# PE filler matmuls, a ScalarE/VectorE split of the first-block transpose copies, and a reordered attention-to-stage-1 hand-over

A Trainium2 kernel in raw Bass for eight cores, reviewed for correctness before it was run.

## The reference

~~~python
import numpy as np
import jax
import jax.numpy as jnp
def _softmax(x, axis=-1):
    return jax.nn.softmax(x, axis=axis)
def _gelu(x):
    return jax.nn.gelu(x, approximate=True)
def _silu(x):
    return jax.nn.silu(x)
def _sigmoid(x):
    return jax.nn.sigmoid(x)
def _layernorm(x, axis=-1, eps=1e-5):
    m = jnp.mean(x, axis=axis, keepdims=True)
    v = jnp.var(x, axis=axis, keepdims=True)
    return (x - m) / jnp.sqrt(v + eps)
def _scatter_add(tgt, idx, src, axis=0):
    return tgt.at[idx].add(src)
def _segment_sum(src, seg, n):
    return jax.ops.segment_sum(src, seg, n)
kernel_name = 'mk_seq_postln_d1_jaxref_1024_1a40e1'
def setup_inputs(seed: int = 0):
    np.random.seed(seed)
    _w = jnp.asarray
    def _L0_attn_setup():
        import jax, jax.numpy as jnp
        import numpy as np
        import math
        B, N, E, D = (4, 8192, 1024, 64)
        key = jax.random.key(seed)
        kx, kq, kk, kv, ko = jax.random.split(key, 5)
        x = jax.random.normal(kx, (B, N, E), dtype=jnp.float32)
        wq = jnp.sign(jax.random.normal(kq, (D, E), dtype=jnp.float32)) / math.sqrt(E)
        wk = jnp.sign(jax.random.normal(kk, (D, E), dtype=jnp.float32)) / math.sqrt(E)
        wv = jnp.sign(jax.random.normal(kv, (D, E), dtype=jnp.float32)) / math.sqrt(E)
        wo = jnp.sign(jax.random.normal(ko, (E, D), dtype=jnp.float32)) / math.sqrt(D)
        return {'x': x, 'wq': wq, 'wk': wk, 'wv': wv, 'wo': wo}
    _L0_attn_in = _L0_attn_setup()
    def _L0_ffn_setup():
        import jax, jax.numpy as jnp
        import numpy as np
        D_IN, D_HID = (1024, 4096)
        def _ternary(key, shape):
            return jax.random.randint(key, shape, -1, 2).astype(jnp.float32)
        def _tlin(x, w, s):
            return jnp.einsum('bsi,oi->bso', x, w) * s
        key = jax.random.key(seed)
        ks = jax.random.split(key, 12)
        inv = lambda fan: 1.0 / np.sqrt(fan).astype(np.float32)
        return {'x': jax.random.normal(ks[0], (4, 2048, D_IN), dtype=jnp.float32), 'w1_w': _ternary(ks[1], (D_HID, D_IN)), 'w1_s': jax.random.uniform(ks[2], (D_HID,), dtype=jnp.float32) * inv(D_IN), 'w2_w': _ternary(ks[3], (D_HID, D_IN)), 'w2_s': jax.random.uniform(ks[4], (D_HID,), dtype=jnp.float32) * inv(D_IN), 'h1_w': _ternary(ks[5], (D_HID, D_HID)), 'h1_s': jax.random.uniform(ks[6], (D_HID,), dtype=jnp.float32) * inv(D_HID), 'h2_w': _ternary(ks[7], (D_HID, D_HID)), 'h2_s': jax.random.uniform(ks[8], (D_HID,), dtype=jnp.float32) * inv(D_HID), 'w3_w': _ternary(ks[9], (D_IN, D_HID)), 'w3_s': jax.random.uniform(ks[10], (D_IN,), dtype=jnp.float32) * inv(D_HID)}
    _L0_ffn_in = _L0_ffn_setup()
    _d = {
        "L0_attn_x": _L0_attn_in["x"],
        "L0_attn_wq": _L0_attn_in["wq"],
        "L0_attn_wk": _L0_attn_in["wk"],
        "L0_attn_wv": _L0_attn_in["wv"],
        "L0_attn_wo": _L0_attn_in["wo"],
        "L0_ffn_w1_w": _L0_ffn_in["w1_w"],
        "L0_ffn_w1_s": _L0_ffn_in["w1_s"],
        "L0_ffn_w2_w": _L0_ffn_in["w2_w"],
        "L0_ffn_w2_s": _L0_ffn_in["w2_s"],
        "L0_ffn_h1_w": _L0_ffn_in["h1_w"],
        "L0_ffn_h1_s": _L0_ffn_in["h1_s"],
        "L0_ffn_h2_w": _L0_ffn_in["h2_w"],
        "L0_ffn_h2_s": _L0_ffn_in["h2_s"],
        "L0_ffn_w3_w": _L0_ffn_in["w3_w"],
        "L0_ffn_w3_s": _L0_ffn_in["w3_s"],
    }
    _x0 = _d["L0_attn_x"]
    _d["L0_attn_x"] = jax.random.normal(jax.random.fold_in(jax.random.key(seed), 1), (1, 16384, 1024), dtype=_x0.dtype)
    del _x0
    return _d
def reference(L0_attn_x, L0_attn_wq, L0_attn_wk, L0_attn_wv, L0_attn_wo, L0_ffn_w1_w, L0_ffn_w1_s, L0_ffn_w2_w, L0_ffn_w2_s, L0_ffn_h1_w, L0_ffn_h1_s, L0_ffn_h2_w, L0_ffn_h2_s, L0_ffn_w3_w, L0_ffn_w3_s):
    def _L0_attn_ref(x, wq, wk, wv, wo):
        import jax, jax.numpy as jnp
        import numpy as np
        import math
        B, N, E, D = (4, 8192, 1024, 64)
        Q = jnp.einsum('bne,de->bnd', x, wq)
        K = jnp.einsum('bne,de->bnd', x, wk)
        V = jnp.einsum('bne,de->bnd', x, wv)
        energy = jnp.einsum('bnd,bne->bde', K, V)
        context = jnp.einsum('bnd,bde->bne', Q, energy)
        context = context * jnp.asarray(math.sqrt(3.0 / D), dtype=context.dtype)
        out = jnp.einsum('bnd,ed->bne', context, wo)
        return out
    def _L0_ffn_ref(x, w1_w, w1_s, w2_w, w2_s, h1_w, h1_s, h2_w, h2_s, w3_w, w3_s):
        import jax, jax.numpy as jnp
        import numpy as np
        D_IN, D_HID = (1024, 4096)
        def _ternary(key, shape):
            return jax.random.randint(key, shape, -1, 2).astype(jnp.float32)
        def _tlin(x, w, s):
            return jnp.einsum('bsi,oi->bso', x, w) * s
        h = jax.nn.silu(_tlin(x, w1_w, w1_s)) * _tlin(x, w2_w, w2_s)
        h = jax.nn.gelu(_tlin(h, h1_w, h1_s), approximate=False)
        h = jax.nn.gelu(_tlin(h, h2_w, h2_s), approximate=False)
        return _tlin(h, w3_w, w3_s)
    x = L0_attn_x
    x = _layernorm(x + _L0_attn_ref(x, L0_attn_wq, L0_attn_wk, L0_attn_wv, L0_attn_wo), axis=-1)
    x = _layernorm(x + _L0_ffn_ref(x, L0_ffn_w1_w, L0_ffn_w1_s, L0_ffn_w2_w, L0_ffn_w2_s, L0_ffn_h1_w, L0_ffn_h1_s, L0_ffn_h2_w, L0_ffn_h2_s, L0_ffn_w3_w, L0_ffn_w3_s), axis=-1)
    return x
~~~

## The kernel before

This version passed the check below.

Parts that the change does not touch are left out, as marked.

~~~python
import math
import numpy as np
import concourse.bass as bass
import concourse.mybir as mybir
from concourse.bass_utils import run_bass_kernel_spmd
from contextlib import ExitStack
F32 = mybir.dt.float32
BF16 = mybir.dt.bfloat16
AF = mybir.ActivationFunctionType
ALU = mybir.AluOpType
NTOK = 16384
E = 1024
EC = E // 128
D = 64
H = 4096
HC = H // 128
OWN = 2048
NG = NTOK // 512
HALF = 1024
CH = 2048
NS = 2
NB = 5
CTX_SCALE = math.sqrt(3.0 / D)
EPS = 1e-5
PER_HALF = 176
FIRST = [(m % 4, m // 4) for m in range(8)]
TURNS = (0, 3, 1, 2, 4, 7, 5, 6)
W3PAIR = (2, 0, 1, 3)
W3BEGIN = (3, 1, 2, 0)
PRODUCTS = ((6, 0), (0, 1), (5, -1), (1, 2), (3, 3), (4, -2), (2, 4))
J1, J3, J2, J4, J6, J5, J7 = range(7)
UNIT = 7 * 512
# ... lines 33 to 35 left out
SLOT = [slot_of(n % PER_HALF) for n in range(2 * PER_HALF)]
BEFORE = [max([p for p in range(n) if SLOT[p] == SLOT[n]], default=-1)
          for n in range(2 * PER_HALF)]
LOADS = [SLOT[:n + 1].count(SLOT[n]) for n in range(2 * PER_HALF)]
_CACHE = {}
def build():
    nc = bass.Bass("TRN2", target_bir_lowering=False, dynamic_dma_scratch_size=2048)
    def din(name, shape):
        return nc.dram_tensor(name, shape, F32, kind="ExternalInput").ap()
    xg = din("xg", [NG, 128, 4096])
    xn = din("xn", [OWN, E])
    kqv = din("kqv", [128, EC * 192])
    wot = din("wot", [D, E])
    w12 = din("w12", [32, 128, CH])
# ... lines 50 to 54 left out
    y = nc.dram_tensor("y", [OWN, E], F32, kind="ExternalOutput").ap()
    x1s = nc.dram_tensor("x1s", [OWN, E], F32).ap()
    x1t = nc.dram_tensor("x1t", [128, EC * HALF], BF16).ap()
    ctx = ExitStack()
    EE = ctx.enter_context
    def sb(name, shape, dt):
        return EE(nc.sbuf_tensor(name, shape, dt))
    def sem(name):
        return EE(nc.semaphore(name))
    def sems(name, n):
        return [sem(f"{name}{i}") for i in range(n)]
    R0 = sb("R0", [128, 4 * 8192], BF16)
    R1 = sb("R1", [128, 2 * 8192], BF16)
    S = sb("S", [128, 40960], BF16)
    WST = sb("WST", [128, NS * CH], F32)
    WR = sb("WR", [128, 3 * UNIT], BF16)
    T3 = sb("T3", [128, 1536], F32)
    SC = sb("SC", [128, 128], F32)
    IDB = sb("IDB", [128, 128], BF16)
    ETB = sb("ETB", [D, D], BF16)
    CST = sb("CST", [128, 1], F32)
    NM = sb("NM", [128, 33], F32)
    MM = sb("MM", [128, 32], F32)
    SSQ = sb("SSQ", [128, 33], F32)
    VAR = sb("VAR", [128, 32], F32)
    SD = sb("SD", [128, 32], F32)
    RS = sb("RS", [128, 32], F32)
    NMR = sb("NMR", [128, 32], F32)
    P = [EE(nc.psum_tensor(f"P{i}", [128, 1024], F32)) for i in range(4)]
    R0F = R0[:].bitcast(F32)
    R1F = R1[:].bitcast(F32)
    SF = S[:].bitcast(F32)
# ... lines 87 to 94 left out
    KQVB = S[:, 28672:30208]
    WOTB = S[0:D, 30720:31744]
    QTA = S[0:D, 33280:34304]
    QTB = S[0:D, 38912:39936]
    M2B = S[0:D, 39936:40960]
    X1T2v = S[:, 30720:38912].rearrange("p (c t) -> p c t", c=EC)
    def kvb(g, lo, hi):
        return S[:, 31744 + (g % 3) * 512 + lo:31744 + (g % 3) * 512 + hi]
    def qt(k):
        return QTA[:, k * 128:(k + 1) * 128] if k < 8 else QTB[:, (k - 8) * 128:(k - 7) * 128]
    X1T = R1[:, 0:8192]
    X1Tv = X1T.rearrange("p (c t) -> p c t", c=EC)
    def xz(u):
        return R1F[:, 4096 + (u % 3) * E:4096 + (u % 3 + 1) * E]
# ... lines 109 to 113 left out
    TS = T3[:, 0:1024]
    DUMP = T3[:].bitcast(BF16)[:, 2048:3072]
# ... lines 116 to 118 left out
    def kvp(g):
        return P[(g % 4) // 2][:, (g % 2) * 512:(g % 2) * 512 + 512]
    def pt(b):
        return P[3][:, b * 512:(b + 1) * 512].bitcast(BF16)
    def r0(hi, g, ic, n=1):
        q = (2 * hi + g) * 8192 + ic * 512
        return R0[:, q:q + 512 * n]
    def r1(hi, ic, n=1):
        return R1[:, hi * 8192 + ic * 512:hi * 8192 + (ic + n) * 512]
    def asum_at(u, f, i, n=1):
        o = u * 10240 + f * 2048 + i * 512
        return S[:, o:o + 512 * n]
    s_id, s_eps = sem("s_id"), sem("s_eps")
    s_kql, s_wol, s_scl, s_s3l = sem("s_kql"), sem("s_wol"), sem("s_scl"), sem("s_s3l")
    s_kc = sem("s_kc")
    s_xl, s_xe, s_xc = sems("s_xl", 4), sems("s_xe", 4), sem("s_xc")
    s_kvq, s_kve, s_qt, s_qte, s_en, s_et = (sem("s_kvq"), sem("s_kve"), sem("s_qt"),
                                             sem("s_qte"), sem("s_en"), sem("s_et"))
    s_m2, s_m2a, s_m2b = sem("s_m2"), sem("s_m2a"), sem("s_m2b")
    s_xn, s_xns = sems("s_xn", 8), sem("s_xns")
    s_xzl, s_xzs = sems("s_xzl", 3), sems("s_xzs", 3)
    s_x1ts, s_x1tl, s_x1c = sem("s_x1ts"), sem("s_x1tl"), sem("s_x1c")
    s_att, s_sum, s_mm2, s_sq, s_var, s_sd, s_rs, s_nmr, s_x1b, s_ln, s_tp, s_te = (
        sem("s_att"), sem("s_sum"), sem("s_mm2"), sem("s_sq"), sem("s_var"), sem("s_sd"),
        sem("s_rs"), sem("s_nmr"), sem("s_x1b"), sem("s_ln"), sem("s_tp"), sem("s_te"))
    s_lna, s_yl = sem("s_lna"), sem("s_yl")
    s_nmb, s_ssb = sem("s_nmb"), sem("s_ssb")
    s_wl, s_cast = sems("s_wl", 4), sem("s_cast")
    s_m1, s_sil, s_hv = sem("s_m1"), sem("s_sil"), sem("s_hv")
    s_wc, s_wa, s_ws, s_sa = sem("s_wc"), sem("s_wa"), sem("s_ws"), sem("s_sa")
    s_un, s_pr = sem("s_un"), sem("s_pr")
    s_k1, s_k3, s_d1, s_d2, s_d3, s_d6, s_c, s_gel = (
        sem("s_k1"), sem("s_k3"), sem("s_d1"), sem("s_d2"), sem("s_d3"), sem("s_d6"),
        sem("s_c"), sem("s_gel"))
    s_w3, s_s3 = sem("s_w3"), sem("s_s3")
    WRF = WR[:].bitcast(F32)
    def wst(n):
        i = SLOT[n]
        return WST[:, i * CH:(i + 1) * CH] if i < 2 else WRF[:, (i - 2) * CH:(i - 1) * CH]
    def wr1(c):
        return WR[:, ((c + 3) % NB) * CH:((c + 3) % NB + 1) * CH]
    def wru(n, f, k=1):
        return WR[:, (n % 3) * UNIT + f * 512:(n % 3) * UNIT + (f + k) * 512]
    def stage1_part(h, m):
        return FIRST[m] if h == 0 and m < 8 else (m // 2, m % 2)
    def out_chunk(c):
        return c // 2 + 16 * (c % 2)
    def pair(m):
        return P[(m + 2) % 3]
    def bank(pi, j):
        b = (7 * pi + j + 6) % 8
        return P[b // 2][:, (b % 2) * 512:(b % 2) * 512 + 512]
    def chunk_done(h, c):
        return c + 5 if h == 0 and c < 4 else 64 * h + 2 * c + 2
    def wait_unit(eng, h, n):
# ... lines 174 to 178 left out
    with nc.Block() as block:
# ... lines 180 to 188 left out
        def _(s_):
# ... lines 190 to 198 left out
            def load_chunk(n):
# ... lines 200 to 202 left out
                if n < NS:
                    s_.wait_ge(s_kc, 2)
                elif c == 165 or c == 166:
                    s_.wait_ge(s_pr, 224 * (h + 1))
                else:
                    ph, pc = BEFORE[n] // PER_HALF, BEFORE[n] % PER_HALF
                    if pc < 32:
                        s_.wait_ge(s_cast, 48 * ph + pc + 1)
                    elif pc < 160:
                        s_.wait_ge(s_wc, 128 * ph + pc - 31)
                    else:
# ... lines 214 to 223 left out
            for g in range(4, NG):
                load_x(g)
            for t in range(4):
                load_xnat(t)
            load_chunk(0)
            load_xnat(4)
            load_xnat(5)
            load_chunk(1)
            load_xnat(6)
            load_xnat(7)
            for n in range(NS, 2 * PER_HALF):
                load_chunk(n)
            s_.wait_ge(s_ln, 16)
            s_.dma_start(out=y[OWN - 128:OWN, 0:512],
                         in_=xz(23)[:, 0:512]).then_inc(s_xzs[2], 16)
            for u in range(21, 24):
                s_.wait_ge(s_xzs[u % 3], 16 * (u // 3 + 1))
            s_.wait_ge(s_yl, 16)
        @block.tensor
        def _(t):
            def attn(k, dst):
                for e in range(2):
                    mm = t.matmul(dst[:, e * 512:(e + 1) * 512], qt(k),
                                  M2B[:, e * 512:(e + 1) * 512], start=True, stop=True)
                mm.then_inc(s_att, 1)
            def turn_first(j):
                k = TURNS[j]
                if j >= 2:
                    t.wait_ge(s_te, j - 1)
                if k % 4 == 3:
                    t.wait_ge(s_x1c, k // 4 + 1)
                else:
                    t.wait_ge(s_x1b, 3 * (k // 4) + k % 4 + 1)
                for c in range(EC):
                    tp = t.transpose(pt(j % 2)[:, c * 128:(c + 1) * 128],
                                     x1p(k)[:, c * 128:(c + 1) * 128], IDB[:])
                tp.then_inc(s_tp, 1)
            def turn(k):
                t.wait_ge(s_x1b, k - 1)
                for c in range(EC):
                    tp = t.transpose(pt(0)[:, c * 128:(c + 1) * 128],
                                     x1b(k)[:, c * 128:(c + 1) * 128], IDB[:])
                tp.then_inc(s_tp, 1)
            def energy(g):
                t.wait_ge(s_kve, g + 1)
                for i in range(4):
                    mm = t.matmul(P[2][0:D, 0:D], kvb(g, i * 128 + 64, i * 128 + 128),
                                  kvb(g, i * 128, i * 128 + 64),
                                  start=(g == 0 and i == 0), stop=(g == NG - 1 and i == 3))
                mm.then_inc(s_en, 1)
            def stage1(h):
                for m in range(64):
                    c, g = stage1_part(h, m)
                    M = 64 * h + m
                    if g == 0:
                        t.wait_ge(s_cast, 48 * h + c + 1)
                    if m >= 3:
                        t.wait_ge(s_hv, M - 2)
                    else:
                        t.wait_ge(s_sum, ((4, 7, 8), (21, 22, 23))[h][m])
                    if m == 0 and h == 0:
                        t.wait_ge(s_te, 4)
                    if m == 4 and h == 0:
                        t.wait_ge(s_te, 8)
                    if m == 0 and h == 1:
                        t.wait_ge(s_x1tl, 16)
                    W = wr1(c)
                    ps = pair(m)
                    for w in range(2):
                        for e in range(EC):
                            mm = t.matmul(ps[:, w * 512:(w + 1) * 512],
                                          W[:, w * 1024 + e * 128:w * 1024 + (e + 1) * 128],
                                          X1T[:, e * HALF + g * 512:e * HALF + g * 512 + 512],
                                          start=(e == 0), stop=(e == EC - 1))
                        if w == 0 and h == 0 and 8 <= m < 40:
                            k = 8 + (m - 8) // 4
                            if m % 4 == 0:
                                t.wait_ge(s_te, k)
                                attn(k, P[3])
                            if m % 4 == 3:
                                turn(k)
                    mm.then_inc(s_m1, 1)
                    if h == 0 and (m == 2 or m == 3):
                        turn_first(2 * m)
                        turn_first(2 * m + 1)
            def wait_bank(h, pi, j):
                Q = 32 * h + pi
                if pi == 0 and j < 2:
                    if h == 0:
                        t.wait_ge(s_te, 16)
                    else:
                        t.wait_ge(s_sum, 24)
                elif pi == 0:
                    t.wait_ge(s_hv, 64 * h + (62, 62, 63, 63, 64)[j - 2])
                elif j == 0:
                    if pi == 1:
                        t.wait_ge(s_hv, 64 * h + 64)
                    else:
                        t.wait_ge(s_gel, 4 * (Q - 1))
                elif j - 1 == J1:
                    t.wait_ge(s_k1, Q)
                elif j - 1 == J3:
                    t.wait_ge(s_k3, Q)
                elif j - 1 == J2:
                    t.wait_ge(s_d1, Q)
                elif j - 1 == J4:
                    t.wait_ge(s_gel, 4 * Q - 3)
                elif j - 1 == J6:
                    t.wait_ge(s_gel, 4 * Q - 2)
                else:
                    t.wait_ge(s_gel, 4 * Q - 1)
            def operand(st, f, ic):
                if f == -1:
                    return r1(0, ic) if st else r0(0, 0, ic)
                if f == -2:
                    return r1(1, ic) if st else r0(1, 1, ic)
                return asum_at(ic // 4, f, ic % 4)
# ... lines 341 to 362 left out
            def last(h):
# ... lines 364 to 370 left out
                Q = 32 * (h + 1)
# ... lines 372 to 390 left out
                        for e in range(2):
                            product(tile, ic, e)
                t.wait_ge(s_cast, 48 * h + 48)
                for tile in range(4):
                    for ic in range(28, HC):
                        for e in range(2):
                            mm = product(tile, ic, e)
                    mm.then_inc(s_w3, 1)
                for tile in range(4, 8):
                    t.wait_ge(s_sum, 16 + 8 * h + tile - 3)
                    if h == 1 and tile == 7:
                        for e in range(2):
                            for ic in range(HC):
                                mm = product(tile, ic, e)
                            mm.then_inc(s_w3, 1)
                    else:
                        for ic in range(HC):
                            for e in range(2):
                                mm = product(tile, ic, e)
                        mm.then_inc(s_w3, 1)
            t.wait_ge(s_kc, 1)
            for g in range(NG):
                if g >= 4:
                    t.wait_ge(s_kve, g - 3)
                if g == NG - 1:
                    for c in range(EC):
                        if c % 2 == 0:
                            t.wait_ge(s_xc, g + c // 2 + 1)
                        for i in range(4):
                            mm = t.matmul(kvp(g)[:, i * 128:(i + 1) * 128],
                                          xbf(g, c * 512 + i * 128, c * 512 + i * 128 + 128),
                                          KQVB[:, c * 192:c * 192 + 128],
                                          start=(c == 0 and i == 0),
                                          stop=(c == EC - 1 and i == 3))
                    mm.then_inc(s_kvq, 1)
                    energy(g - 1)
                    break
                t.wait_ge(s_xc, g + 1)
                for i in range(4):
                    for c in range(EC):
                        mm = t.matmul(kvp(g)[:, i * 128:(i + 1) * 128],
                                      xbf(g, c * 512 + i * 128, c * 512 + i * 128 + 128),
                                      KQVB[:, c * 192:c * 192 + 128],
                                      start=(c == 0), stop=(c == EC - 1))
                if g < 4:
                    if g >= 1:
                        t.wait_ge(s_qte, g)
                    for c in range(EC):
                        mq = t.matmul(P[2][0:D, 512:1024], KQVB[:, c * 192 + 128:c * 192 + 192],
                                      xbf(g, c * 512, c * 512 + 512),
                                      start=(c == 0), stop=(c == EC - 1))
                    mm.then_inc(s_kvq, 1)
                    mq.then_inc(s_qt, 1)
                else:
                    mm.then_inc(s_kvq, 1)
                if g >= 1:
                    energy(g - 1)
            energy(NG - 1)
            t.wait_ge(s_et, 1)
            t.wait_ge(s_kc, 2)
            for e in range(2):
                t.matmul(P[3][0:D, e * 512:(e + 1) * 512], ETB[:],
                         WOTB[:, e * 512:(e + 1) * 512],
                         start=True, stop=True).then_inc(s_m2, 1)
            t.wait_ge(s_qte, 4)
            t.wait_ge(s_m2a, 1)
            t.wait_ge(s_m2b, 1)
            t.wait_ge(s_id, 2)
            for k in range(3):
                attn(k, pair(k))
            for k in range(3, 6):
                t.wait_ge(s_sum, k - 2)
                attn(k, pair(k))
            t.wait_ge(s_sum, 5)
            attn(6, P[0])
            for j in range(4):
                turn_first(j)
            t.wait_ge(s_sum, 6)
            attn(7, P[1])
            for h in range(2):
                stage1(h)
                hidden(h, 0)
                hidden(h, 1)
                last(h)
        @block.scalar
        def _(s):
            def square(k, z, dump):
                s.wait_ge(s_sum, k + 1)
                s.activation(dump, z, AF.Square, bias=0.0, scale=1.0,
                             accum_out=SSQ[:, k:k + 1]).then_inc(s_sq, 1)
            def root(k, n=1):
                s.wait_ge(s_var, (k + 4) // 4 if n == 4 else k - 5)
                s.activation(SD[:, k:k + n], VAR[:, k:k + n], AF.Sqrt, bias=CST[:, 0:1],
                             scale=1.0).then_inc(s_sd, 1)
            def put_first(j):
                k = TURNS[j]
                s.wait_ge(s_tp, j + 1)
                s.copy(X1Tv[:, :, k * 128:(k + 1) * 128],
                       pt(j % 2).rearrange("p (c t) -> p c t", c=EC)).then_inc(s_te, 1)
            def put_x1t2(k):
                s.wait_ge(s_tp, k + 1)
                s.copy(X1T2v[:, :, (k - 8) * 128:(k - 7) * 128],
                       pt(0).rearrange("p (c t) -> p c t", c=EC)).then_inc(s_te, 1)
            def load_xz(u):
                if u >= 3:
                    s.wait_ge(s_xzs[u % 3], 16 * (u // 3))
                if u == 8:
                    s.wait_ge(s_xns, 128)
                src = xn[HALF + u * 128:HALF + (u + 1) * 128, :] if u < 8 else \
                    x1s[(u - 8) * 128:(u - 7) * 128, :]
                s.dma_start(out=xz(u), in_=src).then_inc(s_xzl[u % 3], 16)
            def prep(k):
                u = k - 8
                put_x1t2(k)
                s.wait_ge(s_sum, k + 1)
                s.dma_start(out=x1s[k * 128:(k + 1) * 128, :],
                            in_=xz(u)).then_inc(s_xzs[u % 3], 16)
                if u + 2 < 8:
                    load_xz(u + 2)
                if k == 15:
                    s.wait_ge(s_te, 16)
                    s.dma_start(out=x1t, in_=S[:, 30720:38912]).then_inc(s_x1ts, 16)
            def final(h, tile):
                k = 16 + 8 * h + tile
                u = 8 + 8 * h + tile
                square(k, xz(u), x1b(tile))
                root(k)
                s.wait_ge(s_ln, 8 * h + tile + 1)
                s.dma_start(out=y[(u - 8) * 128:(u - 7) * 128, :],
                            in_=xz(u)).then_inc(s_xzs[u % 3], 16)
                if tile < 6:
                    load_xz(u + 2)
            def final_halves():
                k, u = 31, 23
                for e in range(2):
                    s.wait_ge(s_sum, k + 1 + e)
                    s.activation(x1b(e)[:, 0:512], xz(u)[:, e * 512:(e + 1) * 512], AF.Square,
                                 bias=0.0, scale=1.0,
                                 accum_out=SSQ[:, k + e:k + e + 1]).then_inc(s_sq, 1)
                root(k)
                s.wait_ge(s_nmr, k - 5)
                s.activation(xz(u)[:, 512:1024], xz(u)[:, 512:1024], AF.Identity,
                             bias=NMR[:, k:k + 1], scale=RS[:, k:k + 1]).then_inc(s_lna, 1)
                s.wait_ge(s_lna, 1)
                s.dma_start(out=y[(u - 8) * 128:(u - 7) * 128, 512:1024],
                            in_=xz(u)[:, 512:1024]).then_inc(s_yl, 16)
            def cast_unit(h, n):
                c = PER_HALF * h + 32 + n
# ... lines 539 to 544 left out
            def stage1(h):
                for m in range(64):
                    c, g = stage1_part(h, m)
                    oc = out_chunk(c)
                    M = 64 * h + m
                    if h == 0 and (m == 2 or m == 3):
                        put_first(2 * m)
                        put_first(2 * m + 1)
                    if h == 0 and 8 <= m < 40 and m % 4 == 3:
                        prep(8 + (m - 8) // 4)
                    s.wait_ge(s_m1, M + 1)
                    if M >= 2:
                        s.wait_ge(s_hv, M - 1)
                    s.activation(TS[:, (m % 2) * 512:(m % 2 + 1) * 512], pair(m)[:, 0:512],
                                 AF.Silu, bias=0.0, scale=SC[:, oc:oc + 1]).then_inc(s_sil, 1)
                    if h == 1 and m == 3:
# ... lines 561 to 565 left out
                    if h == 0 and m % 4 == 1 and m // 4 < 8:
                        k = m // 4
                        s.wait_ge(s_sum, k + 1)
                        s.dma_start(out=x1s[k * 128:(k + 1) * 128, :],
                                    in_=xnat(k)).then_inc(s_xns, 16)
                    if m == 61:
                        cast_unit(h, 0)
                cast_unit(h, 1)
            def gelu(h, st, q, half, dst, b, i):
                s.wait_ge(s_c, 4 * (32 * h + 16 * st + q) + i)
                oc = 16 * half + q
                s.activation(dst, b, AF.Gelu, bias=0.0,
                             scale=SC[:, 64 + 32 * st + oc:65 + 32 * st + oc]).then_inc(s_gel, 1)
            def hidden(h, st):
# ... lines 580 to 582 left out
                for q in range(16):
                    pi = 16 * st + q
                    Q = 32 * h + pi
# ... lines 586 to 599 left out
                    gelu(h, st, q, 0, r0(0, 1, q), bank(pi, J5), 3)
                    gelu(h, st, q, 0, r0(0, 0, q) if st else r1(0, q), bank(pi, J7), 4)
            for g in range(NG):
                s.wait_ge(s_kvq, g + 1)
                if g >= 3:
                    s.wait_ge(s_en, g - 2)
                s.copy(kvb(g, 0, 512), kvp(g)).then_inc(s_kve, 1)
                if g < 4:
                    s.wait_ge(s_qt, g + 1)
                    QTx = QTA if g < 2 else QTB
                    s.copy(QTx[:, (g % 2) * 512:(g % 2 + 1) * 512],
                           P[2][0:D, 512:1024]).then_inc(s_qte, 1)
            s.wait_ge(s_en, NG)
            s.activation(ETB[:], P[2][0:D, 0:D], AF.Copy, bias=0.0,
                         scale=CTX_SCALE).then_inc(s_et, 1)
            s.wait_ge(s_m2, 1)
            s.copy(M2B[:, 0:512], P[3][0:D, 0:512]).then_inc(s_m2a, 1)
            s.wait_ge(s_eps, 1)
            for gr in range(2):
                for k in range(4 * gr, 4 * gr + 4):
                    square(k, xnat(k), x1p(8 + k % 4))
                root(4 * gr, 4)
                k = 4 * gr + 3
                s.wait_ge(s_nmr, gr + 1)
                s.activation(x1p(k), xnat(k), AF.Identity, bias=NMR[:, k:k + 1],
                             scale=RS[:, k:k + 1]).then_inc(s_x1c, 1)
                if gr == 0:
                    for j in range(4):
                        put_first(j)
            s.wait_ge(s_scl, 16)
            load_xz(0)
            load_xz(1)
            for h in range(2):
                stage1(h)
                hidden(h, 0)
                hidden(h, 1)
                s.wait_ge(s_pr, 224 * (h + 1))
                s.dma_start(out=S3B, in_=s3v).then_inc(s_s3l, 16)
                load_xz(8 + 8 * h)
                load_xz(9 + 8 * h)
                for tile in range(8):
                    if tile == 7:
                        if h == 1:
                            final_halves()
                        break
                    final(h, tile)
                    if h == 0 and tile == 0:
                        s.wait_ge(s_x1ts, 16)
                        s.dma_start(out=X1T, in_=x1t).then_inc(s_x1tl, 16)
        @block.vector
        def _(v):
            def cast(h, c):
                n = PER_HALF * h + c
                v.wait_ge(s_wl[SLOT[n]], 16 * LOADS[n])
                if c >= 160:
                    wait_unit(v, h, 124 + (c - 160) // 5)
                    v.tensor_copy(w3b(c - 160), wst(n)).then_inc(s_cast, 1)
                    return
                if c >= NB:
                    v.wait_ge(s_m1, chunk_done(h, c - NB))
                elif h == 1:
                    v.wait_ge(s_pr, 224)
                v.tensor_copy(wr1(c), wst(n)).then_inc(s_cast, 1)
            def statistics(k, n):
                i = k // 4 + 1 if n == 4 else k - 5
                v.scalar_tensor_tensor(MM[:, k:k + n], NM[:, k:k + n], 1.0 / (E * E),
                                       NM[:, k:k + n], ALU.mult, ALU.mult).then_inc(s_mm2, 1)
                v.wait_ge(s_sq, k + n)
                v.wait_ge(s_mm2, i)
                v.scalar_tensor_tensor(VAR[:, k:k + n], SSQ[:, k:k + n], 1.0 / E,
                                       MM[:, k:k + n], ALU.mult,
                                       ALU.subtract).then_inc(s_var, 1)
            def factors(k, n):
                i = k // 4 + 1 if n == 4 else k - 5
                v.wait_ge(s_sd, i)
                v.reciprocal(RS[:, k:k + n], SD[:, k:k + n]).then_inc(s_rs, 1)
                v.wait_ge(s_rs, i)
                v.scalar_tensor_tensor(NMR[:, k:k + n], NM[:, k:k + n], -1.0 / E,
                                       RS[:, k:k + n], ALU.mult, ALU.mult).then_inc(s_nmr, 1)
                v.wait_ge(s_nmr, i)
            def attn_add(k, ps, z):
                v.wait_ge(s_att, k + 1)
                v.scalar_tensor_tensor(z, ps[:], 1.0, z, ALU.mult, ALU.add,
                                       accum_out=NM[:, k:k + 1]).then_inc(s_sum, 1)
                v.wait_ge(s_sum, k + 1)
            def add_first(k, ps):
                v.wait_ge(s_xn[k], 16)
                attn_add(k, ps, xnat(k))
            def apply_first(k):
                v.tensor_scalar(x1p(k), xnat(k), RS[:, k:k + 1], NMR[:, k:k + 1], ALU.mult,
                                ALU.add).then_inc(s_x1b, 1)
            def prep(k):
                u = k - 8
                v.wait_ge(s_xzl[u % 3], 16 * (u // 3 + 1))
                attn_add(k, P[3], xz(u))
                statistics(k, 1)
                factors(k, 1)
                if k >= 10:
                    v.wait_ge(s_tp, k - 1)
                v.tensor_scalar(x1b(k), xz(u), RS[:, k:k + 1], NMR[:, k:k + 1], ALU.mult,
                                ALU.add).then_inc(s_x1b, 1)
            def final_sum(h, tile):
                k = 16 + 8 * h + tile
                u = 8 + 8 * h + tile
                a = 8 * h + tile
                ps = P[W3PAIR[tile % 4]]
                v.wait_ge(s_w3, a + 1)
                v.tensor_tensor(ps[:], ps[:], S3B, ALU.mult).then_inc(s_s3, 1)
                v.wait_ge(s_s3, a + 1)
                v.wait_ge(s_xzl[u % 3], 16 * (u // 3 + 1))
                v.scalar_tensor_tensor(xz(u), xz(u), RS[:, a:a + 1], ps[:], ALU.mult, ALU.add,
                                       accum_out=NM[:, k:k + 1]).then_inc(s_sum, 1)
                v.wait_ge(s_sum, k + 1)
            def final_norm(h, tile):
                k = 16 + 8 * h + tile
                u = 8 + 8 * h + tile
                statistics(k, 1)
                factors(k, 1)
                v.tensor_scalar(xz(u), xz(u), RS[:, k:k + 1], NMR[:, k:k + 1], ALU.mult,
                                ALU.add).then_inc(s_ln, 1)
            def final_halves():
                k, u, a = 31, 23, 15
                ps = P[W3PAIR[3]]
                for e in range(2):
                    lo, hi = e * 512, (e + 1) * 512
                    v.wait_ge(s_w3, 16 + e)
                    v.tensor_tensor(ps[:, lo:hi], ps[:, lo:hi], S3B[:, lo:hi],
                                    ALU.mult).then_inc(s_s3, 1)
                    v.wait_ge(s_s3, 16 + e)
                    v.wait_ge(s_xzl[u % 3], 16 * (u // 3 + 1))
                    v.scalar_tensor_tensor(xz(u)[:, lo:hi], xz(u)[:, lo:hi], RS[:, a:a + 1],
                                           ps[:, lo:hi], ALU.mult, ALU.add,
                                           accum_out=NM[:, k + e:k + e + 1]).then_inc(s_sum, 1)
                v.wait_ge(s_sum, k + 2)
                v.tensor_tensor(NM[:, k:k + 1], NM[:, k:k + 1], NM[:, k + 1:k + 2],
                                ALU.add).then_inc(s_nmb, 1)
                v.wait_ge(s_nmb, 1)
                v.scalar_tensor_tensor(MM[:, k:k + 1], NM[:, k:k + 1], 1.0 / (E * E),
                                       NM[:, k:k + 1], ALU.mult, ALU.mult).then_inc(s_mm2, 1)
                v.wait_ge(s_sq, k + 2)
# ... lines 740 to 776 left out
            def weight_sums(h, n):
                N = 128 * h + n + 1
# ... lines 779 to 784 left out
            def combine(h, pi):
                Q = 32 * h + pi
# ... lines 787 to 810 left out
            def stage1(h):
                for m in range(64):
                    c, g = stage1_part(h, m)
                    oc = out_chunk(c)
                    M = 64 * h + m
                    v.wait_ge(s_sil, M + 1)
                    v.scalar_tensor_tensor(
                        r0(oc // 16, g, oc % 16), pair(m)[:, 512:1024], SC[:, 32 + oc:33 + oc],
                        TS[:, (m % 2) * 512:(m % 2 + 1) * 512], ALU.mult,
                        ALU.mult).then_inc(s_hv, 1)
                    if h == 1 and m == 3:
                        final_norm(0, 7)
                    if h == 0 and m < 8:
                        if m == 0 or m >= 4 and m < 7:
                            cast(0, 3 if m == 0 else m)
                    elif g == 0 and c + 3 < 32:
                        cast(h, c + 3)
                    if h == 0 and 8 <= m < 40 and m % 4 == 0:
                        prep(8 + (m - 8) // 4)
# ... lines 830 to 837 left out
            def hidden(h, st):
                for q in range(16):
                    for u in range(4):
# ... lines 841 to 843 left out
                        if n + 2 < 128:
                            weight_sums(h, n + 2)
                        if st == 0 and q == 15 and (u == 1 or u == 2):
                            sums4(h, u - 1)
                        if st == 1 and q == 15 and u == 2:
                            cast(h, 160)
                            cast(h, 161)
                        if st == 1 and q == 15 and u == 3:
                            cast(h, 162)
                    combine(h, 16 * st + q)
            v.wait_ge(s_kql, 16)
            v.tensor_copy(KQVB, WST[:, 0:1536]).then_inc(s_kc, 1)
            for g in range(NG):
                if g < NG - 1:
                    v.wait_ge(s_xl[g % 4], 16 * (g // 4 + 1))
                if g >= 3:
                    v.wait_ge(s_kvq, g - 2)
                    if g < 7:
                        v.wait_ge(s_qt, g - 2)
                if g == NG - 1:
                    for i in range(4):
                        v.wait_ge(s_xe[i], 16)
                        v.tensor_copy(xbf(g, i * 1024, (i + 1) * 1024),
                                      xst(g)[:, i * 1024:(i + 1) * 1024]).then_inc(s_xc, 1)
                    break
                v.tensor_copy(xbf(g, 0, 4096), xst(g)).then_inc(s_xc, 1)
                if g == 0:
                    v.wait_ge(s_wol, 16)
                    v.tensor_copy(WOTB, WST[0:D, CH:CH + E]).then_inc(s_kc, 1)
            v.wait_ge(s_m2, 2)
            v.tensor_copy(M2B[:, 512:1024], P[3][0:D, 512:1024]).then_inc(s_m2b, 1)
            for k in range(4):
                add_first(k, pair(k))
            statistics(0, 4)
            add_first(4, pair(4))
            factors(0, 4)
            for k in range(3):
                apply_first(k)
            cast(0, 0)
            add_first(5, pair(5))
            add_first(6, P[0])
            cast(0, 1)
            add_first(7, P[1])
            statistics(4, 4)
            cast(0, 2)
            factors(4, 4)
            for k in range(4, 7):
                apply_first(k)
            for h in range(2):
                stage1(h)
                hidden(h, 0)
                hidden(h, 1)
                for j in range(3, 16):
                    cast(h, 160 + j)
                v.wait_ge(s_s3l, 16 * (h + 1))
                for tile in range(7):
                    final_sum(h, tile)
                    final_norm(h, tile)
                if h == 0:
                    for c in range(3):
                        cast(1, c)
                    final_sum(0, 7)
                else:
                    final_halves()
    _CACHE['ctx'] = ctx
    return nc
def kernel(**inputs):
    def arr(k):
        return np.asarray(inputs[k], dtype=np.float32)
    x = arr("L0_attn_x").reshape(NTOK, E)
    xg = np.ascontiguousarray(
        x.reshape(NG, 512, EC, 128).transpose(0, 3, 2, 1)).reshape(NG, 128, 4096)
    kqv = np.concatenate([arr("L0_attn_wk"), arr("L0_attn_wv"), arr("L0_attn_wq")], axis=0)
    kqv = kqv.reshape(192, EC, 128).transpose(2, 1, 0).reshape(128, EC * 192)
    def cols(k):
        return arr(k).reshape(-1, 128).T
    def stage1_chunks(k):
        a = arr(k).reshape(2, 16, 128, EC, 128).transpose(1, 0, 4, 3, 2)
        return a.reshape(HC, 128, 1024)
    def hidden_units(k):
# ... lines 924 to 954 left out
~~~

## The change

The change tries to close the gap between the attention phase and stage 1 and to keep the PE clock warm across it. Filler matmuls on resident weights occupy the PE at several of the places where it would wait. The first four transposed blocks are evacuated by ScalarE (turns 0 and 2) and VectorE (turns 1 and 3) in parallel, with a new semaphore `s_tv` for the VectorE half. The attention products for tiles 6 and 7 and the later transposes move inside the first stage-1 steps, and the VectorE self-wait after each residual add moves to the point where the statistics need it.

~~~diff
--- before.py
+++ after.py
@@ -142,8 +142,9 @@
         sem("s_att"), sem("s_sum"), sem("s_mm2"), sem("s_sq"), sem("s_var"), sem("s_sd"),
         sem("s_rs"), sem("s_nmr"), sem("s_x1b"), sem("s_ln"), sem("s_tp"), sem("s_te"))
     s_lna, s_yl = sem("s_lna"), sem("s_yl")
     s_nmb, s_ssb = sem("s_nmb"), sem("s_ssb")
+    s_tv = sem("s_tv")
     s_wl, s_cast = sems("s_wl", 4), sem("s_cast")
     s_m1, s_sil, s_hv = sem("s_m1"), sem("s_sil"), sem("s_hv")
     s_wc, s_wa, s_ws, s_sa = sem("s_wc"), sem("s_wa"), sem("s_ws"), sem("s_sa")
     s_un, s_pr = sem("s_un"), sem("s_pr")
@@ -247,10 +248,14 @@
                                   M2B[:, e * 512:(e + 1) * 512], start=True, stop=True)
                 mm.then_inc(s_att, 1)
             def turn_first(j):
                 k = TURNS[j]
-                if j >= 2:
-                    t.wait_ge(s_te, j - 1)
+                if j == 2 or j == 4:
+                    t.wait_ge(s_te, j // 2)
+                elif j == 3 or j == 5:
+                    t.wait_ge(s_tv, (j - 1) // 2)
+                elif j >= 6:
+                    t.wait_ge(s_te, j - 3)
                 if k % 4 == 3:
                     t.wait_ge(s_x1c, k // 4 + 1)
                 else:
                     t.wait_ge(s_x1b, 3 * (k // 4) + k % 4 + 1)
@@ -270,8 +275,12 @@
                     mm = t.matmul(P[2][0:D, 0:D], kvb(g, i * 128 + 64, i * 128 + 128),
                                   kvb(g, i * 128, i * 128 + 64),
                                   start=(g == 0 and i == 0), stop=(g == NG - 1 and i == 3))
                 mm.then_inc(s_en, 1)
+            def keep_busy(n, dst=P[3][:, 512:1024]):
+                for _ in range(n):
+                    t.matmul(dst, KQVB[:, 0:128], KQVB[:, 512:1024],
+                             start=True, stop=True)
             def stage1(h):
                 for m in range(64):
                     c, g = stage1_part(h, m)
                     M = 64 * h + m
@@ -281,11 +290,12 @@
                         t.wait_ge(s_hv, M - 2)
                     else:
                         t.wait_ge(s_sum, ((4, 7, 8), (21, 22, 23))[h][m])
                     if m == 0 and h == 0:
-                        t.wait_ge(s_te, 4)
+                        t.wait_ge(s_te, 2)
+                        t.wait_ge(s_tv, 2)
                     if m == 4 and h == 0:
-                        t.wait_ge(s_te, 8)
+                        t.wait_ge(s_te, 6)
                     if m == 0 and h == 1:
                         t.wait_ge(s_x1tl, 16)
                     W = wr1(c)
                     ps = pair(m)
@@ -294,24 +304,30 @@
                             mm = t.matmul(ps[:, w * 512:(w + 1) * 512],
                                           W[:, w * 1024 + e * 128:w * 1024 + (e + 1) * 128],
                                           X1T[:, e * HALF + g * 512:e * HALF + g * 512 + 512],
                                           start=(e == 0), stop=(e == EC - 1))
+                        if w == 0 and h == 0 and m == 0:
+                            t.wait_ge(s_sum, 5)
+                            attn(6, P[0])
+                        if w == 0 and h == 0 and (m == 2 or m == 3):
+                            turn_first(2 * m)
+                            turn_first(2 * m + 1)
                         if w == 0 and h == 0 and 8 <= m < 40:
                             k = 8 + (m - 8) // 4
                             if m % 4 == 0:
-                                t.wait_ge(s_te, k)
+                                t.wait_ge(s_te, k - 2)
                                 attn(k, P[3])
                             if m % 4 == 3:
                                 turn(k)
                     mm.then_inc(s_m1, 1)
-                    if h == 0 and (m == 2 or m == 3):
-                        turn_first(2 * m)
-                        turn_first(2 * m + 1)
+                    if h == 0 and m == 0:
+                        t.wait_ge(s_sum, 6)
+                        attn(7, P[1])
             def wait_bank(h, pi, j):
                 Q = 32 * h + pi
                 if pi == 0 and j < 2:
                     if h == 0:
-                        t.wait_ge(s_te, 16)
+                        t.wait_ge(s_te, 14)
                     else:
                         t.wait_ge(s_sum, 24)
                 elif pi == 0:
                     t.wait_ge(s_hv, 64 * h + (62, 62, 63, 63, 64)[j - 2])
@@ -414,8 +430,9 @@
                     t.wait_ge(s_kve, g - 3)
                 if g == NG - 1:
                     for c in range(EC):
                         if c % 2 == 0:
+                            keep_busy(2)
                             t.wait_ge(s_xc, g + c // 2 + 1)
                         for i in range(4):
                             mm = t.matmul(kvp(g)[:, i * 128:(i + 1) * 128],
                                           xbf(g, c * 512 + i * 128, c * 512 + i * 128 + 128),
@@ -444,15 +461,19 @@
                 else:
                     mm.then_inc(s_kvq, 1)
                 if g >= 1:
                     energy(g - 1)
+                if g >= 25:
+                    keep_busy(12 if g < 30 else 4)
             energy(NG - 1)
+            keep_busy(2)
             t.wait_ge(s_et, 1)
             t.wait_ge(s_kc, 2)
             for e in range(2):
                 t.matmul(P[3][0:D, e * 512:(e + 1) * 512], ETB[:],
                          WOTB[:, e * 512:(e + 1) * 512],
                          start=True, stop=True).then_inc(s_m2, 1)
+            keep_busy(4, P[1][:, 512:1024])
             t.wait_ge(s_qte, 4)
             t.wait_ge(s_m2a, 1)
             t.wait_ge(s_m2b, 1)
             t.wait_ge(s_id, 2)
@@ -460,14 +481,11 @@
                 attn(k, pair(k))
             for k in range(3, 6):
                 t.wait_ge(s_sum, k - 2)
                 attn(k, pair(k))
-            t.wait_ge(s_sum, 5)
-            attn(6, P[0])
+            keep_busy(14)
             for j in range(4):
                 turn_first(j)
-            t.wait_ge(s_sum, 6)
-            attn(7, P[1])
             for h in range(2):
                 stage1(h)
                 hidden(h, 0)
                 hidden(h, 1)
@@ -507,9 +525,9 @@
                             in_=xz(u)).then_inc(s_xzs[u % 3], 16)
                 if u + 2 < 8:
                     load_xz(u + 2)
                 if k == 15:
-                    s.wait_ge(s_te, 16)
+                    s.wait_ge(s_te, 14)
                     s.dma_start(out=x1t, in_=S[:, 30720:38912]).then_inc(s_x1ts, 16)
             def final(h, tile):
                 k = 16 + 8 * h + tile
                 u = 8 + 8 * h + tile
@@ -623,10 +641,10 @@
                 s.wait_ge(s_nmr, gr + 1)
                 s.activation(x1p(k), xnat(k), AF.Identity, bias=NMR[:, k:k + 1],
                              scale=RS[:, k:k + 1]).then_inc(s_x1c, 1)
                 if gr == 0:
-                    for j in range(4):
-                        put_first(j)
+                    put_first(0)
+                    put_first(2)
             s.wait_ge(s_scl, 16)
             load_xz(0)
             load_xz(1)
             for h in range(2):
@@ -661,8 +679,9 @@
                     v.wait_ge(s_pr, 224)
                 v.tensor_copy(wr1(c), wst(n)).then_inc(s_cast, 1)
             def statistics(k, n):
                 i = k // 4 + 1 if n == 4 else k - 5
+                v.wait_ge(s_sum, k + n)
                 v.scalar_tensor_tensor(MM[:, k:k + n], NM[:, k:k + n], 1.0 / (E * E),
                                        NM[:, k:k + n], ALU.mult, ALU.mult).then_inc(s_mm2, 1)
                 v.wait_ge(s_sq, k + n)
                 v.wait_ge(s_mm2, i)
@@ -680,9 +699,13 @@
             def attn_add(k, ps, z):
                 v.wait_ge(s_att, k + 1)
                 v.scalar_tensor_tensor(z, ps[:], 1.0, z, ALU.mult, ALU.add,
                                        accum_out=NM[:, k:k + 1]).then_inc(s_sum, 1)
-                v.wait_ge(s_sum, k + 1)
+            def put_first(j):
+                k = TURNS[j]
+                v.wait_ge(s_tp, j + 1)
+                v.tensor_copy(X1Tv[:, :, k * 128:(k + 1) * 128],
+                              pt(j % 2).rearrange("p (c t) -> p c t", c=EC)).then_inc(s_tv, 1)
             def add_first(k, ps):
                 v.wait_ge(s_xn[k], 16)
                 attn_add(k, ps, xnat(k))
             def apply_first(k):
@@ -708,9 +731,8 @@
                 v.wait_ge(s_s3, a + 1)
                 v.wait_ge(s_xzl[u % 3], 16 * (u // 3 + 1))
                 v.scalar_tensor_tensor(xz(u), xz(u), RS[:, a:a + 1], ps[:], ALU.mult, ALU.add,
                                        accum_out=NM[:, k:k + 1]).then_inc(s_sum, 1)
-                v.wait_ge(s_sum, k + 1)
             def final_norm(h, tile):
                 k = 16 + 8 * h + tile
                 u = 8 + 8 * h + tile
                 statistics(k, 1)
@@ -873,17 +895,19 @@
             v.wait_ge(s_m2, 2)
             v.tensor_copy(M2B[:, 512:1024], P[3][0:D, 512:1024]).then_inc(s_m2b, 1)
             for k in range(4):
                 add_first(k, pair(k))
+            cast(0, 0)
             statistics(0, 4)
-            add_first(4, pair(4))
             factors(0, 4)
             for k in range(3):
                 apply_first(k)
-            cast(0, 0)
+            put_first(1)
+            add_first(4, pair(4))
+            put_first(3)
             add_first(5, pair(5))
+            cast(0, 1)
             add_first(6, P[0])
-            cast(0, 1)
             add_first(7, P[1])
             statistics(4, 4)
             cast(0, 2)
             factors(4, 4)
~~~

## The check

The check is the build for the chip, then a run in the instruction-level simulator with its race detector on. The run must end, and the outputs must be finite and agree with the reference within bounds. The ways it can end:

A. it passes
B. a data race: two accesses to the same memory (SBUF, PSUM or DRAM) that nothing orders, a PSUM bank conflict among them
C. a semaphore race: a wait that different increments can meet, or an increment or clear that is not ordered with a wait and can change what the wait sees
D. deadlock or hang: instructions wait on each other for ever, whether the build finds the cycle, the simulator stops, or the run times out
E. NaN or inf turns up in an output or on the way
F. wrong values: finite, but they differ from the reference by more than the check allows
G. a read of memory that was never written or still holds another tile's data, or an access out of bounds
H. the build refuses the kernel: no space, an operand or instruction that the hardware rules do not allow, or a check of the builder such as low-precision accumulation
I. the chip stops the program with an error

## The review, before the run

**Transpose banks (P[3], banks 6 and 7).** `TURNS` sends even j to bank 6 and odd j to bank 7.
- ScalarE now copies j=0,2 (`s_te` 1,2). VectorE copies j=1,3 (`s_tv` 1,2). ScalarE copies j=4..7 in stage 1 (`s_te` 3..6) and tiles 8..15 (`s_te` 7..14).
- PE waits match. j=2 and 4 need `s_te` 1 and 2; j=3 and 5 need `s_tv` 1 and 2; j=6 and 7 need `s_te` 3 and 4. Each is the copy that last read that bank.
- Stage-1 m=0 needs tokens 0..511, which is `s_te`≥2 and `s_tv`≥2. m=4 needs `s_te`≥6. `attn(k, P[3])` needs k-2, so 6 for k=8 and 13 for k=15.
- `wait_bank` and the `x1t` store use 14 = 2+4+8. Every visible threshold was renumbered.
- Each of the two semaphores has one incrementing engine.

**Filler writes.** The default target is bank 7.
- During the K/V loop nothing else uses P[3], and the open groups are in banks 0–5, so a `start=True` in bank 7 clears nobody's bits.
- After the M2 product, VectorE reads bank 7, and the filler goes to `P[1][:, 512:1024]`. That is kvp(31), whose reader finished before `energy(NG - 1)` through `s_kve`≥32.
- `keep_busy(14)` follows `t.wait_ge(s_m2b, 1)`, so bank 7 is free again.
- Repeated overwrites come from PE alone, which completes matmuls in program order. The Trainium skill's PSUM page says PSUM writes land in issue order.
- The operands are KQVB, filled before `s_kc`≥1. KQVB is at S 28672:30208. The `xnat` and `x1p` definitions are not shown; eight fp32 tiles plus twelve bf16 slots come to exactly 28672 columns, so they appear to end where KQVB starts. If `x1b` reuses that space, its first write follows `attn(8)`, after all fillers on PE.

**Attention 6 and 7.** `attn(6, P[0])` waits `s_sum`≥5, when tile 4 has left P[0]. `attn(7, P[1])` waits 6, when tile 5 has left P[1]. m=0 accumulates in P[2], free at `s_sum`≥4. m=1 and m=2 wait 7 and 8 before using P[0] and P[1]. The insertions fall between the w=0 and w=1 groups, except `attn(7, P[1])`, which follows `mm.then_inc(s_m1, 1)`, and `mm` is local to `attn`, so `s_m1` still marks the last stage-1 matmul.

**Deadlock trace.**
- VectorE adds tiles 0..3, casts chunk 0, finishes the first factors, applies 0..2, then waits `s_tp`≥2 in `put_first(1)`.
- PE reaches turns 0 and 1 needing only `s_sum`≥3, `s_x1b`≥1 and `s_x1c`≥1, all earlier. Turn 2 needs ScalarE's copy 0; turn 3 needs VectorE's copy 1.
- `add_first(4)` uses `attn(4)`, already issued. `put_first(3)` follows turn 3.
- Of the casts, m=0 needs `cast(0, 0)` only. `attn(6)` then releases `add_first(6)`, and `attn(7)` releases `add_first(7)`.
- m=2's inner turns need `apply_first(4)` and x1c(7), neither of which needs `s_m1`=3. m=3's inner turns need ScalarE's copies 4 and 5, which it makes before waiting `s_m1`≥3.
- `cast(0, 0)` and `cast(0, 1)` keep their order, and their loads are issued before anything that waits on them.

**Dropped self-wait.** `attn_add` and `final_sum` no longer wait on `s_sum`. Every VectorE reader of `NM` or of the sum passes `v.wait_ge(s_sum, k + n)` in `statistics` first: 4, 8, and k+1 in `prep` and `final_norm`, which is 24 for the delayed `final_norm(0, 7)`. `final_halves` keeps its own wait. Adds left unwaited in a row touch different tiles and different NM columns.

**X1T.** VectorE writes blocks 3 and 2 while ScalarE writes 0 and 1; the elements are disjoint. The old version already had interleaved X1T reads and writes running at once. The later reload of X1T is ordered through PE, which waited `s_tv`.

**Build and numerics.** One more semaphore, legal operand shapes, no change in arithmetic.

**Least trusted.** The renumbered `s_te`: a wait for 15 or 16 in the parts left out would never be met. Second is the repeated PE overwrite of one bank under the race detector.

Chances: A 0.88, B 0.04, C 0.01, D 0.04, E 0.005, F 0.01, G 0.005, H 0.01, I 0.00
Forecast: A

## The result

The version passed the check. It also gave the right result on a Trainium2 chip.

## Which parts matter

Each of these was run through the same check:

- the change without its part at lines 285 to 301 (from `t.wait_ge(s_te, 4)`) of the kernel before: deadlocked ("DeadlockException: Deadlock detected! / simulate(): machine quiescent with 5 timeline(s) still parked — deadlock: /   core 0 I-136: parked on SemWait { wait: SyncWait { sync_type: semaphore, id: 164, ant_name: Some("s_cast"), wait_mode: sem_ge_imm, wait_value: Some(3), wait_reg: None }, receive_overhead_ns: 0 }")
- the change without its part at lines 684 to 885 (from `v.wait_ge(s_sum, k + 1)`) of the kernel before: deadlocked ("DeadlockException: Deadlock detected! / simulate(): machine quiescent with 5 timeline(s) still parked — deadlock: /   core 0 I-134: parked on SemWait { wait: SyncWait { sync_type: semaphore, id: 164, ant_name: Some("s_cast"), wait_mode: sem_ge_imm, wait_value: Some(2), wait_reg: None }, receive_overhead_ns: 0 }")

## Why

The version holds because each moved piece of work got a matching count, and each wait sits after what it needs.

**Counts for the transpose copies.** ScalarE raises `s_te` for turns 0, 2, 4, 5, 6 and 7, then for tiles 8 to 15, which makes 14. VectorE raises `s_tv` for turns 1 and 3. Even turns use bank 6 and odd turns bank 7. Each `turn_first` wait names the copy that last read its bank: turn 3 waits `s_tv`≥1, turn 5 `s_tv`≥2, turn 6 `s_te`≥3, turn 7 `s_te`≥4.

**First run with a part left out (lines 285 to 301).** This part holds the new stage-1 thresholds, `attn(6, P[0])`, and the turns for j=4 to 7. With it reverted, `attn(6)` is issued nowhere.
- On VectorE, `cast(0, 1)` comes before `add_first(6)` and `cast(0, 2)` after it. VectorE stops at `s_att`≥7 with `s_cast` at 2.
- On PE, trip m=0 is back to `t.wait_ge(s_te, 4)`. ScalarE has made only copies 0 and 2, and its next `s_te` increment follows `square(6)`, which needs `s_sum`≥7.
- The message names a wait for `s_cast` 3. PE is still at m=0, so among the printed lines this fits `load_chunk` when `BEFORE[n]` is 2. That wait is a victim, not the cause.

By the code, restoring the wait for 4 alone would also stop the kernel. `attn(6)` stands after that wait on PE, and ScalarE's third `s_te` increment needs tile 6. That smaller slip was not run.

**Second run with a part left out (lines 684 to 885).** VectorE has no `put_first` and its old order returns, so nothing increments `s_tv`.
- On PE, `turn_first(3)` waits `s_tv`≥1 and stands before stage 1, which holds `attn(6)`.
- On VectorE, the old order runs `cast(0, 0)`, `add_first(5)`, `add_first(6)`, `cast(0, 1)`. It stops at `s_att`≥7 with `s_cast` at 1, which fits the reported wait for 2.

In each run the lines that stay still wait for something that is now issued nowhere: `attn(6)` in the first, the `s_tv` increments in the second.

**Fillers.** In the K/V loop the default target is bank 7, free until the M2 product. `keep_busy(4, P[1][:, 512:1024])` leaves bank 7 alone while VectorE copies M2 from it. That half is `kvp(31)`, already read, since `energy(NG - 1)` waited for `s_kve`≥32. `keep_busy(14)` comes after `t.wait_ge(s_m2b, 1)`. With the default target in the middle call, nothing would keep PE from writing bank 7 before or while VectorE reads it (not run).

**Attention inside stage 1.** `attn(6)` writes P[0] after `s_sum`≥5, and m=1 takes P[0] only after 7. `attn(7)` writes P[1] after 6, and m=2 takes it after 8. Trip m=0 uses P[2].

**Moved self-wait.** `statistics` now begins with `v.wait_ge(s_sum, k + n)`, ahead of its read of `NM`. Without that line, nothing in the printed VectorE code would order the last sum of a group before the read. The Trainium skill's page "VectorE: DVE Perf Modes" reports stale reads from same-engine write-then-read pairs issued back to back with no semaphore, as `add_first(7)` and `statistics(4, 4)` would be. That variant was not run.

**Not settled.** No run isolates the fillers or the moved wait, and no timing is shown. Waits in the parts left out cannot be counted; only the pass covers them.

## On a chip

The result states that this version also gave the right result on a Trainium2 chip, so correctness there does not rest on the simulator alone. Whether the fillers keep the PE clock up is open: the skill's page "TensorE: Matmul & The Clock Gate" ties that clock to recent activity in a free-running window, and no timing is shown.

## The review in hindsight

The forecast of A was right. Two steps decided it: the recount of `s_te` against `s_tv` for every turn, and the deadlock trace that put `put_first(1)`, `add_first(4)` and `put_first(3)` in order against the PE's turns.

The trace also noted that "`attn(6)` then releases `add_first(6)`". That is the link missing when the stage-1 part is left out. Its line "turn 3 needs VectorE's copy 1" is the one that breaks when VectorE's copies are left out.

Naming the renumbered `s_te` as the place of least trust was sound. One of the two runs restores old `s_te` thresholds, though together with other lines. The review could have added that `t.wait_ge(s_te, 4)` at m=0 would close a cycle by itself, since ScalarE's third increment lies behind tile 6. No step in it is contradicted by the runs.

## What to carry to other kernels

When copies that raised one semaphore are split over two engines, recount every threshold of the old semaphore and give each bank's next writer the count of the engine that last read that bank, and check that each reader of the copied data waits for both engines where it needs both. When work moves past a wait in one engine's stream, walk the other engines' streams in code order and check that none needs the moved work to meet that wait. In a deadlock report, the semaphore printed may belong to a victim; use the unmet wait value to bound how far its incrementing engine got, then see what that engine waits for.
